# A change to a kernel

A Trainium2 kernel in Tile. Each change is traced through the code before it is run; then its result is given, and at the end why.

## The inputs

From the reference program:

~~~python
kernel_name = 'mk_adj_resnorm_d2_adj_512_871908'
def setup_inputs(seed: int = 0):
    np.random.seed(seed)
    _w = jnp.asarray
    def _rec_inputs():
        import jax
        import jax.numpy as jnp
        _gk = jax.random.key(seed)
        x = -0.001547 + 1.001 * jax.random.normal(jax.random.fold_in(_gk, 1), (128, 128, 512), jnp.float32)
        _a = jax.random.bernoulli(jax.random.fold_in(_gk, 2), 0.0625, (128, 128))
        _a = jnp.logical_or(_a, jnp.swapaxes(_a, -1, -2))
        _a = jnp.logical_or(_a, jnp.eye(128, dtype=bool))
        _af = _a.astype(jnp.float32)
        _af = _af * jax.random.uniform(jax.random.fold_in(_gk, 3), (128, 128), jnp.float32, 0.05, 0.237401)
        adj = _af
        return x, adj
    x, adj = _rec_inputs()
    def _L0_gnn_setup():
        import jax, jax.numpy as jnp
        import numpy as np
        key = jax.random.key(seed)
        k1, k2, k3, k4 = jax.random.split(key, 4)
        B, D, N = (4, 128, 512)
        scale = 1.0 / np.sqrt(2 * D)
        x = jax.random.normal(k1, (B, D, N), dtype=jnp.float32)
        W1 = jax.random.normal(k2, (D, D), dtype=jnp.float32) * scale
        W2 = jax.random.normal(k3, (D, D), dtype=jnp.float32) * scale
        b = jax.random.normal(k4, (D,), dtype=jnp.float32) * scale
        return {'x': x, 'W1': W1, 'W2': W2, 'b': b}
    _L0_gnn_all = _L0_gnn_setup()
    _L0_gnn_in = {k: v for k, v in _L0_gnn_all.items() if k in ('b', )}
    del _L0_gnn_all
    def _L1_gnn_setup():
        import jax, jax.numpy as jnp
        import numpy as np
        B, N, D, H = (16, 1025, 512, 8)
        LN_EPS = 1e-05
        def _make_mask(key, n):
            n_proto = n - 1
            adj = jax.random.bernoulli(key, 0.03, (n_proto, n_proto)).astype(jnp.float32)
            adj = jnp.clip(adj + adj.T + jnp.eye(n_proto, dtype=jnp.float32), 0.0, 1.0)
            mask = jnp.zeros((n, n), dtype=jnp.float32)
            mask = mask.at[0, :].set(1.0).at[:, 0].set(1.0)
            mask = mask.at[1:, 1:].set(adj)
            return mask
        key = jax.random.key(seed)
        ks = jax.random.split(key, 7)
        s = 1.0 / np.sqrt(D)
        return {'x': jax.random.normal(ks[0], (B, N, D), dtype=jnp.float32), 'w_qkv': jax.random.uniform(ks[1], (D, 3 * D), dtype=jnp.float32, minval=-s, maxval=s), 'w_proj': jax.random.uniform(ks[2], (D, D), dtype=jnp.float32, minval=-s, maxval=s), 'b_proj': jnp.zeros((D,), dtype=jnp.float32), 'ln_gamma': jnp.ones((D,), dtype=jnp.float32), 'ln_beta': jnp.zeros((D,), dtype=jnp.float32), 'attn_mask': _make_mask(ks[3], N)}
    _L1_gnn_all = _L1_gnn_setup()
    _L1_gnn_in = {k: v for k, v in _L1_gnn_all.items() if k in ('w_qkv', 'w_proj', 'b_proj', 'ln_gamma', 'ln_beta', )}
    del _L1_gnn_all
    return {
        "x": x,
        "adj": adj,
        "L0_gnn_b": _L0_gnn_in["b"],
        "L1_gnn_w_qkv": _L1_gnn_in["w_qkv"],
        "L1_gnn_w_proj": _L1_gnn_in["w_proj"],
        "L1_gnn_b_proj": _L1_gnn_in["b_proj"],
        "L1_gnn_ln_gamma": _L1_gnn_in["ln_gamma"],
        "L1_gnn_ln_beta": _L1_gnn_in["ln_beta"],
    }
~~~

## The kernel

This version passes the check below.

~~~python
from contextlib import ExitStack
import concourse.bass as bass
import concourse.tile as tile
from concourse import mybir
from concourse.masks import make_identity
from concourse._compat import with_exitstack
FP = mybir.dt.float32
AF = mybir.ActivationFunctionType
ALU = mybir.AluOpType
AX = mybir.AxisListType
H = 8
EPS = 1e-5
MASKED = -1e30
ORDER = ("p1", "p7", "p5", "p6", "p2", "p4", "p3")
B11, T1, B21, B22, T2, T3, T4, KEPT = range(8)
B12 = {"q": T1, "k": T1, "v": T1, "o": KEPT}
RIGHT = {"p1": B11, "p2": B21, "p3": B22, "p4": T4, "p5": T1, "p6": T2, "p7": T3}
BANK = {"p1": "a", "p2": "a", "p7": "c", "p4": "c", "p5": "d", "p3": "d", "p6": "b"}
@with_exitstack
def tile_adj_resnorm_d2(
    ctx: ExitStack,
    tc: tile.TileContext,
    x: bass.AP,
    adj: bass.AP,
    b0: bass.AP,
    w_qkv: bass.AP,
    w_proj: bass.AP,
    b_proj: bass.AP,
    ln_gamma: bass.AP,
    ln_beta: bass.AP,
    out: bass.AP,
):
    nc = tc.nc
    B, T, D = x.shape
    P = 128
    G = 4
    assert T == P and D == 512 and B % G == 0
    NG = B // G
    KC = D // P
    HD = D // H
    HP = H // 2
    scale = HD ** -0.5
    HT = 2 * P
    const = ctx.enter_context(tc.tile_pool(name="const", bufs=1))
    xpool = ctx.enter_context(tc.tile_pool(name="xpool", bufs=17))
    half = ctx.enter_context(tc.tile_pool(name="half", bufs=3))
    work = ctx.enter_context(tc.tile_pool(name="work", bufs=1))
    small = ctx.enter_context(tc.tile_pool(name="small", bufs=6))
    ps_b = ctx.enter_context(tc.tile_pool(name="ps_b", bufs=1, space=bass.MemoryType.PSUM))
    ps_2 = ctx.enter_context(tc.tile_pool(name="ps_2", bufs=1, space=bass.MemoryType.PSUM))
    ps_1 = ctx.enter_context(tc.tile_pool(name="ps_1", bufs=2, space=bass.MemoryType.PSUM))
    xt = {}
    def load_x(b):
        xt[b] = xpool.tile([P, D], FP, tag="xt", name=f"xt_{b}")
        nc.sync.dma_start(xt[b], x[b])
    adj_sb = const.tile([P, P], FP, name="adj_sb")
    b0_sb = const.tile([P, 1], FP, name="b0_sb")
    ident = const.tile([P, P], FP, name="ident")
    make_identity(nc, ident)
    mhalf = const.tile([P, 1], FP, name="mhalf")
    nc.vector.memset(mhalf, -0.5)
    W = {}
    def load_w(name, src):
        w = const.tile([P, 8 if name == "o" else 7, 2, HT], FP, name=f"w_{name}")
        W[name] = w
        s = src.rearrange("(h c p) (d f) -> h p d c f", p=P, c=2, d=2)
        for h in range(2):
            for d in range(2):
                nc.sync.dma_start(w[:, B12[name] if (h, d) == (0, 1) else 2 * h + d], s[h, :, d])
    def weight_sums(name, engines, first=0):
        w, b12 = W[name], B12[name]
        todo = [(T3, B22, b12), (T1, b12, B11), (T2, B22, T1), (T4, B21, T2)]
        for e, (o, i0, i1) in zip(engines, todo[first:]):
            e.tensor_tensor(w[:, o], w[:, i0], w[:, i1], op=ALU.subtract)
    def load_row(vec, name):
        t = const.tile([P, D], FP, name=name)
        nc.sync.dma_start(t, bass.AP(tensor=vec.tensor, offset=vec.offset, ap=[[0, P], [1, D]]))
        return t
    wsrc = {n: w_qkv[:, i * D : (i + 1) * D] for i, n in enumerate(("q", "k", "v"))}
    wsrc["o"] = w_proj
    nc.sync.dma_start(adj_sb, adj)
    load_x(0)
    load_x(1)
    nc.sync.dma_start(b0_sb, b0.rearrange("(p o) -> p o", o=1))
    for b in range(2, G + 2):
        load_x(b)
    load_w("q", wsrc["q"])
    load_w("k", wsrc["k"])
    beta_sb = load_row(ln_beta, "beta_sb")
    load_w("v", wsrc["v"])
    load_x(G + 2)
    load_x(G + 3)
    load_w("o", wsrc["o"])
    bproj_sb = load_row(b_proj, "bproj_sb")
    gamma_sb = load_row(ln_gamma, "gamma_sb")
    adjT_ps = ps_1.tile([P, P], FP, tag="ps1", name="adjT_ps")
    nc.tensor.transpose(adjT_ps, adj_sb, ident)
    adjT = const.tile([P, P], FP, name="adjT")
    nc.scalar.copy(adjT, adjT_ps)
    mask = const.tile([P, P], FP, name="mask")
    mask_b = mask[:, None, :].to_broadcast([P, H, P])
    def stats(src, name):
        st = small.tile([P, 6], FP, tag="bnst", name=f"st_{name}")
        nc.vector.bn_stats(st, src)
        mv = small.tile([P, 2], FP, tag="mv", name=f"mv_{name}", bufs=8)
        nc.vector.bn_aggr(mv, st)
        return mv
    def rstd_of(mv, name):
        r = small.tile([P, 1], FP, tag="rstd", name=f"rstd_{name}", bufs=8)
        nc.gpsimd.tensor_scalar(r, mv[:, 1:2], EPS, None, op0=ALU.add)
        nc.gpsimd.tensor_tensor(r, r, mhalf, op=ALU.pow)
        return r
    norm0 = {}
    pa0 = {}
    def layer0_conv(b, ps=None):
        pa0[b] = ps_1.tile([P, D], FP, tag="ps1", name=f"pa_{b}") if ps is None else ps
        nc.tensor.matmul(pa0[b], adjT, xt[b], start=True, stop=True)
    def layer0_stats(b):
        mv = stats(xt[b], f"0_{b}")
        norm0[b] = mv, rstd_of(mv, f"0_{b}")
    def layer0_shift(b, eng=None):
        eng = eng or nc.gpsimd
        mv, rstd = norm0[b]
        r = small.tile([P, 1], FP, tag="r", name=f"r_{b}")
        nc.vector.tensor_reduce(r, pa0.pop(b), AX.X, ALU.max)
        eng.tensor_scalar(r, r, b0_sb, 0.0, op0=ALU.add, op1=ALU.max)
        m = small.tile([P, 1], FP, tag="m", name=f"m_{b}")
        eng.tensor_tensor(m, mv[:, 0:1], r, op=ALU.add)
        sh = small.tile([P, 1], FP, tag="sh", name=f"sh_{b}")
        eng.tensor_scalar(sh, r, m, rstd, op0=ALU.subtract, op1=ALU.mult)
        norm0[b] = rstd, sh
    def layer0_norm(b):
        rstd, sh = norm0.pop(b)
        nc.scalar.activation(xt[b], xt[b], AF.Identity, bias=sh, scale=rstd)
    xT = {}
    def transpose_x(b):
        h, j = b // 2, b % 2
        if h not in xT:
            xT[h] = half.tile([P, KC, HT], FP, tag="xT", name=f"xT_{h}")
        pt = ps_1.tile([P, KC, P], FP, tag="ps1", name=f"ptx_{b}")
        for c in range(KC):
            nc.tensor.transpose(pt[:, c, :], xt[b][:, c * P : (c + 1) * P], ident)
        nc.scalar.copy(xT[h][:, :, j * P : (j + 1) * P], pt)
    def add_beta(b):
        nc.gpsimd.tensor_tensor(xt[b], xt[b], beta_sb, op=ALU.add)
    lefts = {}
    def left_blocks(key, h0, h1):
        lefts[key] = {"p1": h0[:, 0:2, :], "p2": h0[:, 2:4, :], "a21": h1[:, 0:2, :], "p4": h1[:, 2:4, :]}
    def left_sums(key):
        s = lefts[key]
        def make(p, tag, i0, i1, op, bufs=1):
            s[p] = work.tile([P, 2, HT], FP, tag=tag, name=f"{tag}_{key[0]}{key[1]}", bufs=bufs)
            nc.vector.tensor_tensor(s[p], s[i0], s[i1], op=op)
        make("p7", "s3", "p1", "a21", ALU.subtract)
        make("p5", "s1", "a21", "p4", ALU.add)
        make("p6", "s2", "p5", "p1", ALU.subtract)
        make("p3", "s4", "p2", "p6", ALU.subtract, bufs=2)
    class Block:
        def __init__(self, name, w, left, transposed, dst):
            self.name, self.w, self.left, self.transposed = name, W[w], left, transposed
            self.dst = dst
            self.bank, self.t = {}, {}
        def tmp(self, n):
            self.t[n] = work.tile([P, 2, HT], FP, tag=f"b{n}", name=f"b{n}_{self.name}")
            return self.t[n]
        def multiply(self, p):
            bank, first = BANK[p], BANK[p] not in self.bank
            if first:
                self.bank[bank] = ps_b.tile([P, 2, HT], FP, tag=f"bank_{bank}", name=f"ps{bank}_{self.name}")
            ps, a, w = self.bank[bank], self.left[p], self.w[:, RIGHT[p]]
            for c in range(2):
                cs = slice(c * P, (c + 1) * P)
                for kc in range(2):
                    lhsT, rhs = (w[:, kc, cs], a[:, kc, :]) if self.transposed else (a[:, kc, cs], w[:, kc, :])
                    nc.tensor.matmul(
                        ps[:, c, :], lhsT, rhs, start=(first and c == 0 and kc == 0),
                        stop=(c == 1 and kc == 1), skip_group_check=True,
                    )
        def step(self, p):
            self.multiply(p)
            bank, t = self.bank, self.t
            add = lambda o, i0, i1: nc.vector.tensor_tensor(o, i0, i1, op=ALU.add)
            if p == "p1":
                nc.scalar.copy(self.tmp("t1"), bank["a"])
            elif p == "p7":
                nc.scalar.copy(self.tmp("t7"), bank["c"])
            elif p == "p5":
                add(self.tmp("t57"), bank["d"], t["t7"])
            elif p == "p6":
                add(self.tmp("u2"), bank["b"], t["t1"])
                add(self.dst(1, 1), t["t57"], t["u2"])
            elif p == "p2":
                nc.scalar.copy(self.dst(0, 0), bank["a"])
            elif p == "p4":
                add(self.dst(1, 0), bank["c"], t["u2"])
            elif p == "p3":
                add(self.dst(0, 1), bank["d"], t["u2"])
    qT, kT, vv, oT, oo = {}, {}, {}, {}, {}
    def qk_block(name, store, g):
        for h in (2 * g, 2 * g + 1):
            store[h] = half.tile([P, KC, HT], FP, tag="qkv", name=f"{name}T_{h}", bufs=8)
        dst = lambda t, d: store[2 * g + t][:, 2 * d : 2 * d + 2, :]
        return Block(f"{name}{g}", name, lefts["x", g], True, dst)
    def row_block(name, w, store, left, g, tag, bufs):
        for h in (2 * g, 2 * g + 1):
            store[h] = half.tile([P, 2, D], FP, tag=tag, name=f"{name}_{h}", bufs=bufs)
        dst = lambda t, d: store[2 * g + t][:, :, d * HT : (d + 1) * HT]
        return Block(f"{name}{g}", w, left, False, dst)
    E = {}
    def scores(b):
        h, j = b // 2, b % 2
        ts = slice(j * P, (j + 1) * P)
        psc = ps_2.tile([P, 2, HP, P], FP, tag="ps2", name=f"psc_{b}")
        for hp in range(HP):
            for s in range(2):
                rs = slice(s * HD, (s + 1) * HD)
                nc.tensor.matmul(psc[:, s, hp, :], qT[h][rs, hp, ts], kT[h][rs, hp, ts], start=True, stop=True)
        e = work.tile([P, H, P], FP, tag="e", name=f"e_{b}", bufs=2)
        nc.vector.scalar_tensor_tensor(
            e, psc.rearrange("p s a m -> p (s a) m"), scale, mask_b, op0=ALU.mult, op1=ALU.add,
        )
        nmax = small.tile([P, H], FP, tag="nmax", name=f"nmax_{b}", bufs=2)
        nc.vector.tensor_reduce(nmax, e, AX.X, ALU.max, negate=True)
        E[b] = e, nmax
    def exps(b):
        e, nmax = E[b]
        sums = small.tile([P, H], FP, tag="sums", name=f"sums_{b}", bufs=2)
        for j in range(H):
            nc.scalar.activation(
                e[:, j, :], e[:, j, :], AF.Exp, bias=nmax[:, j : j + 1], accum_out=sums[:, j : j + 1],
            )
        E[b] = e, sums
    def normalize(b):
        e, sums = E[b]
        rsum = small.tile([P, H], FP, tag="rsum", name=f"rsum_{b}", bufs=2)
        nc.vector.reciprocal(rsum, sums)
        nc.vector.tensor_tensor(e, e, rsum[:, :, None].to_broadcast([P, H, P]), op=ALU.mult)
    eT = {}
    def transpose_e(b):
        e, _ = E.pop(b)
        ppt = ps_2.tile([P, H, P], FP, tag="ps2", name=f"ppt_{b}")
        for j in range(H):
            nc.tensor.transpose(ppt[:, j, :], e[:, j, :], ident)
        eT[b] = work.tile([P, H, P], FP, tag="eT", name=f"eT_{b}")
        nc.scalar.copy(eT[b], ppt)
    def attend(b):
        h, j = b // 2, b % 2
        if j == 0:
            oT[h] = half.tile([P, KC, HT], FP, tag="oT", name=f"oT_{h}")
        et = eT.pop(b)
        pav = ps_1.tile([P, HP, P], FP, tag="ps1", name=f"pav_{b}")
        for hp in range(HP):
            for s in range(2):
                hd = 2 * hp + s
                nc.tensor.matmul(
                    pav[s * HD : (s + 1) * HD, hp, :], vv[h][:, j, hd * HD : (hd + 1) * HD],
                    et[:, s * HP + hp, :], start=True, stop=True,
                )
        nc.scalar.copy(oT[h][:, :, j * P : (j + 1) * P], pav)
    F, PO = {}, {}
    def end1(b):
        o = oo[b // 2][:, b % 2, :]
        nc.vector.tensor_tensor(o, PO.pop(b, o), bproj_sb, op=ALU.add)
        mv = stats(o, f"1_{b}")
        F[b] = mv, rstd_of(mv, f"1_{b}")
    def end2(b):
        o = oo[b // 2][:, b % 2, :]
        mv, rstd = F[b]
        t = work.tile([P, D], FP, tag="t", name=f"t_{b}", bufs=2)
        y = xt[b]
        nc.vector.scalar_tensor_tensor(t, o, mv[:, 0:1], gamma_sb, op0=ALU.subtract, op1=ALU.mult)
        nc.vector.tensor_tensor(y, o, y, op=ALU.add)
        nc.vector.scalar_tensor_tensor(y, t, rstd, y, op0=ALU.mult, op1=ALU.add)
        mv2 = stats(y, f"2_{b}")
        rstd2 = rstd_of(mv2, f"2_{b}")
        sh = small.tile([P, 1], FP, tag="sh2", name=f"sh2_{b}")
        nc.gpsimd.tensor_scalar(sh, mv2[:, 0:1], rstd2, -1.0, op0=ALU.mult, op1=ALU.mult)
        F[b] = rstd2, sh
    def end3(b):
        rstd2, sh = F.pop(b)
        y = xt.pop(b)
        nc.scalar.activation(y, y, AF.Identity, bias=sh, scale=rstd2)
        nc.sync.dma_start(out[b], y)
    def plain_o(b):
        h, j = b // 2, b % 2
        if h not in oo:
            oo[h] = half.tile([P, 2, D], FP, tag="o", name=f"o_{h}")
        po = ps_1.tile([P, D], FP, tag="ps1", name=f"po_{b}")
        for d in range(2):
            for kc in range(KC):
                w = W["o"][:, ((B11, KEPT), (B21, B22))[kc // 2][d], kc % 2]
                nc.tensor.matmul(
                    po[:, d * HT : (d + 1) * HT], oT[h][:, kc, j * P : (j + 1) * P], w,
                    start=(d == 0 and kc == 0), stop=(d == 1 and kc == KC - 1), skip_group_check=True,
                )
        PO[b] = po
    events = []
    def at(i, k, f, *a):
        events.append(((i, k), len(events), f, a))
    def x_sums(g):
        left_blocks(("x", g), xT[2 * g], xT[2 * g + 1])
        left_sums(("x", g))
    def o_sums(g):
        left_blocks(("o", g), oT[2 * g], oT[2 * g + 1])
        left_sums(("o", g))
    def block_at(make, places):
        box = []
        at(places[0][0], places[0][1] - 0.5, lambda: box.append(make()))
        for i, k, p in places:
            at(i, k, lambda p=p: box[0].step(p))
    in_slot = lambda i, order=ORDER: [(i, k, p) for k, p in enumerate(order)]
    first_tail = B - G
    for b in range(B):
        g, j = b // G, b % G
        if b < first_tail:
            at(b, 1.1, scores, b)
            at(b, 2.1, exps, b)
            at(b, 5.1, normalize, b)
        if b + 1 < first_tail:
            at(b + 1, 3.1, transpose_e, b)
            at(b + 1, 5.2, attend, b)
        if g >= 1:
            pre = G * (g - 2) + 2 + j
            if b >= 2 * G:
                at(pre - 2, 6.1, load_x, b)
            if b >= G + 2:
                at(pre - 1, 2.2, layer0_conv, b)
            early = b == G
            at(pre - 1 + early, 2.3, layer0_stats, b)
            at(pre - 1 + early, 2.4, layer0_shift, b)
            at(pre, 0.1 + 3 * early, layer0_norm, b)
            at(pre, 4.1, transpose_x, b)
            at(pre, 5.3, add_beta, b)
        post = G * (g + 1) + 2 + j
        if post < first_tail:
            at(post, 0.2, end1, b)
            at(post, 3.2, end2, b)
            at(post, 6.2, end3, b)
    v_block = lambda g: row_block("v", "v", vv, lefts["x", g], g, "qkv", 8)
    o_block = lambda g: row_block("o", "o", oo, lefts["o", g], g, "o", 3)
    for g in range(NG):
        if g >= 1:
            at(G * (g - 1) + 1, 6.3, x_sums, g)
        order = ORDER if g else ("p1", "p2", "p7", "p5", "p6", "p4", "p3")
        block_at(lambda g=g: qk_block("q", qT, g), in_slot(G * (g - 1) + 2, order))
        block_at(lambda g=g: qk_block("k", kT, g), in_slot(G * (g - 1) + 3))
        places = in_slot(G * g)
        if g == 0:
            places = [(i // 7, i % 7, p) for i, p in zip((0, 2, 4, 6, 7, 9, 11), ORDER)]
        if g < NG - 1:
            block_at(lambda g=g: v_block(g), places)
        if g < NG - 2:
            at(G * (g + 1), 6.3, o_sums, g)
            block_at(lambda g=g: o_block(g), in_slot(G * (g + 1) + 1))
    def tail():
        a, b, c, d = range(B - 4, B)
        s, t, u, w = range(B - 8, B - 4)
        v = v_block(NG - 1)
        v.step("p1"); end1(s - 2); v.step("p7"); scores(a); exps(a); v.step("p5")
        v.step("p6"); end2(s - 2); transpose_e(w); v.step("p2"); normalize(a); attend(w)
        end1(s - 1); v.step("p4"); v.step("p3"); o_sums(NG - 2); end3(s - 2)
        o = o_block(NG - 2)
        transpose_e(a); o.step("p1"); scores(b); exps(b); end2(s - 1); attend(a)
        o.step("p7"); plain_o(a); o.step("p5"); normalize(b); transpose_e(b); end3(s - 1)
        end1(a); o.step("p6"); scores(c); exps(c); attend(b); end2(a); o.step("p2"); o.step("p4")
        normalize(c); plain_o(b); transpose_e(c); end3(a); o.step("p3"); end1(b); scores(d); exps(d)
        attend(c); end1(s); end2(b); plain_o(c); end2(s); normalize(d); end3(b); end1(c)
        transpose_e(d); end3(s); end1(t); end2(c); attend(d); end3(c); end2(t); end1(u); end3(t)
        plain_o(d); end2(u); end1(w); end3(u); end1(d); end2(w); end3(w); end2(d); end3(d)
    at(first_tail, 0, tail)
    V, GP = nc.vector, nc.gpsimd
    for b, bank in enumerate("abcd"):
        layer0_conv(b, ps_b.tile([P, D], FP, tag=f"bank_{bank}", name=f"pa_{b}"))
    start_ps = ps_2.tile([P, 2, D], FP, tag="ps2", name="start_ps")
    for b in range(3):
        layer0_stats(b)
    layer0_shift(0, V)
    layer0_norm(0)
    transpose_x(0)
    layer0_conv(G, start_ps[:, 0])
    layer0_shift(1, V)
    layer0_norm(1)
    transpose_x(1)
    layer0_conv(G + 1, start_ps[:, 1])
    layer0_stats(3)
    layer0_shift(2, V)
    layer0_norm(2)
    layer0_shift(3, V)
    layer0_norm(3)
    weight_sums("q", [GP, GP, V, V])
    V.tensor_scalar(mask, adj_sb, 0.0, MASKED, op0=ALU.is_equal, op1=ALU.mult)
    xT[1] = half.tile([P, KC, HT], FP, tag="xT", name="xT_1")
    left_blocks(("x", 0), xT[0], xT[1])
    at(-2, 0.1, transpose_x, 2)
    at(-2, 0.2, transpose_x, 3)
    at(-2, 0.3, left_sums, ("x", 0))
    at(-2, 3.3, lambda: [add_beta(b) for b in range(G)])
    at(-2, 3.5, weight_sums, "k", [GP, GP, GP, GP])
    at(-1, 3.5, weight_sums, "v", [GP, GP, GP, GP])
    at(0, 4.5, weight_sums, "o", [GP, GP, GP, GP])
    for _, _, f, a in sorted(events, key=lambda e: e[:2]):
        f(*a)
    last = {}
    for i in list(nc.cur_bb.bb.instructions):
        if i.engine in last:
            tc.add_manual_dep(
                i, last[i.engine],
                mybir.DependencyInfo(mybir.DependencyClass.NoSync, mybir.DependencyReason.DATA),
                reason="order",
            )
        last[i.engine] = i.name
_INS = [
    "x", "adj", "L0_gnn_b", "L1_gnn_w_qkv", "L1_gnn_w_proj", "L1_gnn_b_proj",
    "L1_gnn_ln_gamma", "L1_gnn_ln_beta",
]
def kernel(**inputs):
    import numpy as _np
    import concourse.bacc as _bacc
    import concourse.tile as _tile
    from concourse.bass_utils import run_bass_kernel_spmd as _run
    nc = _bacc.Bacc("TRN2", target_bir_lowering=False, num_devices=1)
    arrays, args = {}, []
    for name in _INS:
        a = _np.ascontiguousarray(inputs[name])
        arrays[f"in_{name}_dram"] = a
        args.append(nc.dram_tensor(f"in_{name}_dram", a.shape, mybir.dt.from_np(a.dtype), kind="ExternalInput").ap())
    args.append(nc.dram_tensor("out_dram", inputs["x"].shape, FP, kind="ExternalOutput").ap())
    with _tile.TileContext(nc) as tc:
        tile_adj_resnorm_d2(tc, *args)
    r = _run(nc, [arrays], core_ids=[0])
    return r.results[0]["out_dram"]
~~~

## The check

Each version is built for the chip and then run in the instruction-level simulator with its race detector on. The run must end, and the outputs must be finite and agree with the reference within bounds. A version can fail by a data race, a semaphore race, a deadlock, NaN or inf, wrong values, a read of memory that it has not written, or a refusal by the build. The simulator fills memory that was never written with NaN and refuses most reads of bytes that still belong to an earlier tile. Tile gives a tile its slot at its first write; tiles of one tag take their slots in the order in which the code first writes them, while other ready work may be reordered; a deadlock over slots is found when the kernel is built. The race detector takes semaphore waits and drains, with what follows from them, as order. Queue order serves between TensorE's matmuls and transposes, except in the row-tile case below; on another engine it does not order a compute instruction's write after an earlier compute instruction's read, whatever the distance. It also counts as data races, when nothing orders them, two engines on one PSUM bank and 32-partition quadrant, reads included; two matmuls from different row tiles of one tiling mode into one bank and quadrant; and two Pool instructions in which different Q7 cores both read or both write the same 16 partitions, the cores being counted from each operand's start partition. A wait on an engine's compute instruction covers its earlier compute instructions. Most reads of SBUF or PSUM bytes last written under another tensor's name are refused, padding included.

## Change 1, to the kernel above

~~~diff
--- before.py
+++ after.py
@@ -146,11 +146,12 @@
     lefts = {}
     def left_blocks(key, h0, h1):
         lefts[key] = {"p1": h0[:, 0:2, :], "p2": h0[:, 2:4, :], "a21": h1[:, 0:2, :], "p4": h1[:, 2:4, :]}
-    def left_sums(key):
+    def left_sums(key, eng=None):
         s = lefts[key]
+        eng = eng or nc.vector
         def make(p, tag, i0, i1, op, bufs=1):
             s[p] = work.tile([P, 2, HT], FP, tag=tag, name=f"{tag}_{key[0]}{key[1]}", bufs=bufs)
-            nc.vector.tensor_tensor(s[p], s[i0], s[i1], op=op)
+            eng.tensor_tensor(s[p], s[i0], s[i1], op=op)
         make("p7", "s3", "p1", "a21", ALU.subtract)
         make("p5", "s1", "a21", "p4", ALU.add)
         make("p6", "s2", "p5", "p1", ALU.subtract)
@@ -241,7 +242,7 @@
         ppt = ps_2.tile([P, H, P], FP, tag="ps2", name=f"ppt_{b}")
         for j in range(H):
             nc.tensor.transpose(ppt[:, j, :], e[:, j, :], ident)
-        eT[b] = work.tile([P, H, P], FP, tag="eT", name=f"eT_{b}")
+        eT[b] = work.tile([P, H, P], FP, tag="eT", name=f"eT_{b}", bufs=2)
         nc.scalar.copy(eT[b], ppt)
     def attend(b):
         h, j = b // 2, b % 2
@@ -269,7 +270,7 @@
         t = work.tile([P, D], FP, tag="t", name=f"t_{b}", bufs=2)
         y = xt[b]
         nc.vector.scalar_tensor_tensor(t, o, mv[:, 0:1], gamma_sb, op0=ALU.subtract, op1=ALU.mult)
-        nc.vector.tensor_tensor(y, o, y, op=ALU.add)
+        (nc.gpsimd if b >= B - 2 * G else nc.vector).tensor_tensor(y, o, y, op=ALU.add)
         nc.vector.scalar_tensor_tensor(y, t, rstd, y, op0=ALU.mult, op1=ALU.add)
         mv2 = stats(y, f"2_{b}")
         rstd2 = rstd_of(mv2, f"2_{b}")
@@ -285,7 +286,7 @@
         h, j = b // 2, b % 2
         if h not in oo:
             oo[h] = half.tile([P, 2, D], FP, tag="o", name=f"o_{h}")
-        po = ps_1.tile([P, D], FP, tag="ps1", name=f"po_{b}")
+        po = ps_b.tile([P, D], FP, tag=f"bank_{'abcd'[b % 4]}", name=f"po_{b}")
         for d in range(2):
             for kc in range(KC):
                 w = W["o"][:, ((B11, KEPT), (B21, B22))[kc // 2][d], kc % 2]
@@ -319,6 +320,9 @@
         if b + 1 < first_tail:
             at(b + 1, 3.1, transpose_e, b)
             at(b + 1, 5.2, attend, b)
+        elif b + 1 == first_tail:
+            at(b, 5.6, transpose_e, b)
+            at(b, 6.6, attend, b)
         if g >= 1:
             pre = G * (g - 2) + 2 + j
             if b >= 2 * G:
@@ -332,10 +336,15 @@
             at(pre, 4.1, transpose_x, b)
             at(pre, 5.3, add_beta, b)
         post = G * (g + 1) + 2 + j
-        if post < first_tail:
+        if g < NG - 3:
             at(post, 0.2, end1, b)
             at(post, 3.2, end2, b)
             at(post, 6.2, end3, b)
+        elif g == NG - 3:
+            post = G * (g + 1) + 2 + j // 2
+            at(post, 0.2 + j % 2 * 3, end1, b)
+            at(post, 2.2 + j % 2 * 3, end2, b)
+            at(post, 4.2 + j % 2 * 2, end3, b)
     v_block = lambda g: row_block("v", "v", vv, lefts["x", g], g, "qkv", 8)
     o_block = lambda g: row_block("o", "o", oo, lefts["o", g], g, "o", 3)
     for g in range(NG):
@@ -355,18 +364,19 @@
     def tail():
         a, b, c, d = range(B - 4, B)
         s, t, u, w = range(B - 8, B - 4)
+        o_sums(NG - 2)
+        o = o_block(NG - 2)
+        o.step("p1"); o.step("p7"); scores(a); exps(a); o.step("p5"); o.step("p6"); normalize(a)
+        scores(b); o.step("p2"); exps(b); o.step("p4"); transpose_e(a); o.step("p3")
+        left_sums(("x", NG - 1), nc.gpsimd)
         v = v_block(NG - 1)
-        v.step("p1"); end1(s - 2); v.step("p7"); scores(a); exps(a); v.step("p5")
-        v.step("p6"); end2(s - 2); transpose_e(w); v.step("p2"); normalize(a); attend(w)
-        end1(s - 1); v.step("p4"); v.step("p3"); o_sums(NG - 2); end3(s - 2)
-        o = o_block(NG - 2)
-        transpose_e(a); o.step("p1"); scores(b); exps(b); end2(s - 1); attend(a)
-        o.step("p7"); plain_o(a); o.step("p5"); normalize(b); transpose_e(b); end3(s - 1)
-        end1(a); o.step("p6"); scores(c); exps(c); attend(b); end2(a); o.step("p2"); o.step("p4")
-        normalize(c); plain_o(b); transpose_e(c); end3(a); o.step("p3"); end1(b); scores(d); exps(d)
-        attend(c); end1(s); end2(b); plain_o(c); end2(s); normalize(d); end3(b); end1(c)
-        transpose_e(d); end3(s); end1(t); end2(c); attend(d); end3(c); end2(t); end1(u); end3(t)
-        plain_o(d); end2(u); end1(w); end3(u); end1(d); end2(w); end3(w); end2(d); end3(d)
+        v.step("p1"); normalize(b); end1(s); v.step("p7"); transpose_e(b); end2(s); v.step("p5")
+        scores(c); exps(c); end1(t); v.step("p6"); end3(s); v.step("p2"); v.step("p4"); normalize(c)
+        scores(d); end2(t); v.step("p3"); end1(u)
+        attend(a); attend(b); exps(d); end3(t); end2(u); plain_o(a); transpose_e(c); end1(a); end1(w)
+        normalize(d); end3(u); end2(w); transpose_e(d); plain_o(b); end1(b); end2(a)
+        attend(c); attend(d); end3(w); end2(b); plain_o(c); end3(a); end1(c); end2(c); end3(b)
+        plain_o(d); end1(d); end3(c); end2(d); end3(d)
     at(first_tail, 0, tail)
     V, GP = nc.vector, nc.gpsimd
     for b, bank in enumerate("abcd"):
~~~

### Trace

1. The diff, in order.
 - `left_sums` gains `eng`; it writes tags s3, s1, s2 (one slot each) and s4 (two).
 - `eT` goes from one slot to `bufs=2` (4096 bytes per partition each).
 - In `end2`, `y = o + y` moves to Pool for b >= 120.
 - `po` moves from tag ps1 to `bank_{'abcd'[b % 4]}` in `ps_b`.
 - `transpose_e(123)` and `attend(123)` become events at (123, 5.6) and (123, 6.6).
 - The end events of group 29 (b = 116..119) are packed into slots 122 and 123.
 - The tail runs o block 30 first, recomputes the x sums of group 31 on Pool, then runs v block 31.

2. Does SBUF still hold everything? Slots are rounded up to 32 bytes.
 - const: four 512-byte tiles 2048, b0_sb and mhalf 64, w_q, w_k and w_v 3 x 14336 = 43008, w_o 16384, three rows 6144; 67648 together.
 - xpool: 17 x 2048 = 34816.
 - half: xT 12288, qkv 32768, oT 12288, o 12288; 69632.
 - work: s3, s1, s2 6144, s4 4096, four block temporaries 8192, e 8192, eT 8192, t 4096; 38912.
 - small: bnst 192, mv 256, rstd 256, r, m and sh 576, nmax, sums and rsum 192, sh2 192; 1664.
 - The sum is 212672. The Trainium skill's SBUF page gives about 208 KiB usable after the descriptor scratch, which is 212992. It fits with little left. Small constants that the builder may keep are not printed, so the margin is thin but positive.

3. PSUM. `po` is [128, 512] fp32, 2 KiB, the size the bank tags already have. The pools hold 4 + 2 + 2 = 8 banks, as before. b = 124..127 take banks a, b, c, d.

4. Can a slot wait form a cycle? The last loop chains each engine's instructions in the written order, so a tag is safe when, at every first write, fewer than `bufs` older tiles still have accesses later in the text. The tags are counted so.
 - eT, tail: `transpose_e(a)`, `transpose_e(b)`, then `attend(a); attend(b)`; later c and d, then `attend(c); attend(d)`. At most two are live, and there are two slots. With one slot the second copy would have waited on a later attend; the added slot closes this.
 - e: a and b are live together and both are transposed before `scores(c)`; then c and d. In slot 123, e_122 leaves at 3.1 and e_123 at 5.6. Two slots suffice.
 - ps2: every psc is read by its scalar_tensor_tensor and every ppt by its copy inside the same function. One slot suffices.
 - nmax and sums: both are consumed before two more appear.

5. The qkv tag has eight slots. When v31 first writes, qT and kT 63 are live, two tiles. vv[61] was last read by `attend(123)` at (123, 6.6), before the tail. Two plus two fit.

6. The o tag has three slots. Block 29 in slot 121 fills oo[58] and oo[59]; `end2(119)` at (123, 5.2) is their last reader. The tail then writes oo[61] and oo[60], and oo[62] at `end1(a)`. oo[63] is first written at `end1(c)`, after `end2(t)` and `end2(w)` are written. All three slots are enough.

7. oT has three slots. At (121, 5.2) oT[58] and oT[59] still serve block 29 and oT[60] takes the third slot. oT[61] comes at (123, 5.2). oT[62] is written at `attend(a)`, after o block 30 has all its multiplies. No cycle.

8. Are the moved producers early enough? `o_sums(30)` needs columns from b = 120..123. `attend(122)` is at (123, 5.2). `normalize(123)` 5.1, `transpose_e(123)` 5.6 and `attend(123)` 6.6 follow in order, and the tail sorts at (124, 0). b = 122 takes the first branch since 123 < 124, b = 123 takes the `elif`, so each is done once. vv[61] comes from slot 120.

9. Group 29: b = 116 has 0.2, 2.2, 4.2 and b = 117 has 3.2, 5.2, 6.2 in slot 122; 118 and 119 do the same in slot 123. Block 29 ended in slot 121. Groups to 28 (b up to 115) keep their old slots, the last at 121. The tail has end1, end2, end3 for each of 120..127 in that order. No output row is lost or done twice.

10. Suspicion: does v31 use stale sums? The x31 sums made at (121, 6.3) serve q31 and k31 in slots 122 and 123; `o_sums(30)` then takes their single slots. `left_sums(("x", NG - 1), nc.gpsimd)` replaces `s["p7"]`, `s["p5"]`, `s["p6"]` and `s["p3"]` in the same dict before `v = v_block(NG - 1)`. Its inputs xT[62] and xT[63] are the last xT tiles, so nothing overwrote them. "p6" reads the new "p5", and "p3" the new "p6". The new s3, s1 and s2 tiles wait for the o block's matmuls through the tag. The tiles repeat names such as `s3_x31`; nothing printed shows that a second tile object of one name is an error.

11. Are the Pool operands legal? The sums and `y` have only SBUF operands, all starting at partition 0, so core k touches its own 16 partitions in each. The GPSIMD page of the Trainium skill warns only of partitions another core wrote; none here. Vector's write of `o`, Pool's read and write of `y`, and Vector's later read are cross-engine dependencies on named tiles that Tile sems.

12. Does `po` collide in its bank? `plain_o(a)` follows `v.step("p3")`, so each bank's block tile has its last multiply and evacuation written already; the tag makes PE wait for the reader. Within `po`, start is set only at d = 0, kc = 0, which clears the bits of the whole bank (Trainium skill, PSUM page); the d = 1 half then overwrites first and adds after. K is 128, so no row tiles mix. `end1` reads one PSUM input. `plain_o(a)` needs oT[62] from `attend(a)`, which precedes it; c and d likewise.

13. Block order in the tail is p1, p7, p5, p6, p2, p4, p3 for both blocks, so t1, t7, t57 and u2 are each written before use, and block o finishes with u2 before v rewrites it. mv and rstd hold only a few live tiles of eight, since each end1 is soon followed by its end2 and end3.

14. Weighing: no cycle, unordered access or stale operand was found. The riskiest new access is v31 reading the rebuilt sums, closed by the rebuild standing before `v_block(NG - 1)` and after `o.step("p3")`. The remaining doubts are the thin SBUF margin and the repeated tile names. The forecast is a pass.

Verdict before the run: it passes the check (chance of passing: 83 in 100).

### Result

The version passed the check.

## Why change 1 passed

A near version deadlocked:

~~~text
DeadlockException: Deadlock detected!
Tile s3_o30_18301 (needed by I-18302, InstTensorTensor from kernel.py::153) is waiting for a slot of tag 's3' of pool 'work' (bufs=1); all of that tag's slots are held by s3_x31_17995.
If the tiles on a line above must be live at the same time, raise bufs= for their tag or give some of them another tag.
  line 436, in kernel: with _tile.TileContext(nc) as tc:
~~~

From that version to this one (the hunks that bear on the fault; one other is left out):

~~~diff
--- before.py
+++ after.py
@@ -147,9 +147,10 @@
     def left_blocks(key, h0, h1):
         lefts[key] = {"p1": h0[:, 0:2, :], "p2": h0[:, 2:4, :], "a21": h1[:, 0:2, :], "p4": h1[:, 2:4, :]}
-    def left_sums(key):
+    def left_sums(key, eng=None):
         s = lefts[key]
+        eng = eng or nc.vector
         def make(p, tag, i0, i1, op, bufs=1):
             s[p] = work.tile([P, 2, HT], FP, tag=tag, name=f"{tag}_{key[0]}{key[1]}", bufs=bufs)
-            nc.vector.tensor_tensor(s[p], s[i0], s[i1], op=op)
+            eng.tensor_tensor(s[p], s[i0], s[i1], op=op)
         make("p7", "s3", "p1", "a21", ALU.subtract)
         make("p5", "s1", "a21", "p4", ALU.add)
@@ -242,5 +243,5 @@
         for j in range(H):
             nc.tensor.transpose(ppt[:, j, :], e[:, j, :], ident)
-        eT[b] = work.tile([P, H, P], FP, tag="eT", name=f"eT_{b}")
+        eT[b] = work.tile([P, H, P], FP, tag="eT", name=f"eT_{b}", bufs=2)
         nc.scalar.copy(eT[b], ppt)
     def attend(b):
@@ -367,13 +368,14 @@
         o = o_block(NG - 2)
         o.step("p1"); o.step("p7"); scores(a); exps(a); o.step("p5"); o.step("p6"); normalize(a)
-        scores(b); exps(b); o.step("p2"); o.step("p4"); transpose_e(a); normalize(b); o.step("p3")
+        scores(b); o.step("p2"); exps(b); o.step("p4"); transpose_e(a); o.step("p3")
+        left_sums(("x", NG - 1), nc.gpsimd)
         v = v_block(NG - 1)
-        v.step("p1"); end1(s); v.step("p7"); end2(s); v.step("p5"); end1(t); v.step("p6"); end3(s)
-        v.step("p2"); end2(t); transpose_e(b); v.step("p4"); end1(u); v.step("p3"); end3(t)
-        scores(c); exps(c); attend(a); end2(u); plain_o(a); end1(w); end3(u)
-        attend(b); end2(w); normalize(c); scores(d); exps(d); plain_o(b); end1(a); end3(w)
-        transpose_e(c); end2(a); end1(b); normalize(d); end3(a); attend(c); end2(b)
-        plain_o(c); end3(b); transpose_e(d); end1(c); attend(d); end2(c); plain_o(d); end3(c)
-        end1(d); end2(d); end3(d)
+        v.step("p1"); normalize(b); end1(s); v.step("p7"); transpose_e(b); end2(s); v.step("p5")
+        scores(c); exps(c); end1(t); v.step("p6"); end3(s); v.step("p2"); v.step("p4"); normalize(c)
+        scores(d); end2(t); v.step("p3"); end1(u)
+        attend(a); attend(b); exps(d); end3(t); end2(u); plain_o(a); transpose_e(c); end1(a); end1(w)
+        normalize(d); end3(u); end2(w); transpose_e(d); plain_o(b); end1(b); end2(a)
+        attend(c); attend(d); end3(w); end2(b); plain_o(c); end3(a); end1(c); end2(c); end3(b)
+        plain_o(d); end1(d); end3(c); end2(d); end3(d)
     at(first_tail, 0, tail)
     V, GP = nc.vector, nc.gpsimd
~~~

The tag s3 of pool work has one slot, so each `p7` sum waits for the previous holder's last reader, and that reader must not stand in the queues behind work that needs the sum. In the near version the message shows s3_o30_18301 waiting while s3_x31_17995 holds that slot. The differing lines explain why: its tail goes from the o block straight to `v = v_block(NG - 1)`, with no rebuild, so v31's `p7` multiply still reads s3_x31. That multiply stands behind the o block's multiplies on TensorE, which need s3_o30, while s3_o30 needs it done. The last loop of the kernel chains each engine's instructions in written order, so nothing can step round the cycle.

Here `left_sums(("x", NG - 1), nc.gpsimd)` stands after `o.step("p3")`. It replaces the dict entries, so the first s3_x31 is last read by k31 in slot 123, before `o_sums(NG - 2)`. The rebuilt tile then waits only for o multiplies already written. s1 and s2 follow the same rule, which comes from the code and the message.

A second cycle, not run, also sits in the near version's lines: eT_b waits for `attend(a)`, which stands behind `scores(c)`, whose ps2 slot waits for the eT_b copy. `bufs=2` on eT removes it.

On a chip. No chip run of this version is shown, and a pass in the simulator leaves that open.

The trace in hindsight. The forecast was right. Step 10 decided it: it places the old x31 readers in slots 122 and 123, lets `o_sums(30)` take the single slots, and rebuilds the sums before v31. It frames the danger as stale sums, whereas the near run shows a slot deadlock; the facts it sets down close both. Step 4 closes the eT cycle separately. No conclusion is false here. One detail of step 7 is: at (121, 5.2) block 29 has no read of oT[58] or oT[59] left to write, since its p2 and p4 stand at 4 and 5 and its p3 at 6 reads the s4 tile; the count errs on the safe side. The 212672-byte sum recounts correctly, just under about 208 KiB. The pass settles both open doubts for this build: the space fits, and the repeated tile names are accepted. Step 2 left unprinted builder constants open, and step 10 left the name check open; both said so.

To carry over. When a change reorders blocks that share a one-slot tag under chained engine order, check that every reader of the old tile is written before the first use of the new one. If a later block still needs the old contents, look for a rebuild after the intervening block.
